# A change to a kernel

A Trainium2 kernel in Tile for eight cores. Each change is traced through the code before it is run; then its result is given, and at the end why.

## The inputs

From the reference program:

~~~python
kernel_name = 'mk_sandwich_d1_jaxref_r4_3895c6'
_drawn_inputs = setup_float32
def setup_float32(seed: int=0):
    np.random.seed(seed)
    _w = jnp.asarray
    def _L0_attn_setup():
        import jax, jax.numpy as jnp
        import numpy as np
        import math
        B, S, D = (4, 512, 256)
        H = 16
        HD = D // H
        DL = 64
        LAMBDA_DECAY = 0.01
        key = jax.random.key(0)
        ks = jax.random.split(key, 8)
        sc = lambda fan_in: 1.0 / math.sqrt(fan_in)
        return {'x': jax.random.normal(ks[0], (B, S, D), dtype=jnp.float32), 'W_q': jax.random.normal(ks[1], (D, D), dtype=jnp.float32) * sc(D), 'W_k': jax.random.normal(ks[2], (D, D), dtype=jnp.float32) * sc(D), 'W_v': jax.random.normal(ks[3], (D, D), dtype=jnp.float32) * sc(D), 'W_o': jax.random.normal(ks[4], (D, D), dtype=jnp.float32) * sc(D), 'W_down_kv': jax.random.normal(ks[5], (D, DL), dtype=jnp.float32) * sc(D), 'W_up_k': jax.random.normal(ks[6], (DL, D), dtype=jnp.float32) * sc(DL), 'W_up_v': jax.random.normal(ks[7], (DL, D), dtype=jnp.float32) * sc(DL)}
    _L0_attn_in = _L0_attn_setup()
    def _L0_ffn_setup():
        import jax, jax.numpy as jnp
        import numpy as np
        HIDDEN = 256
        N_ROUTED = 16
        N_SHARED = 2
        TOP_K = 2
        MID_R = HIDDEN // 4
        MID_S = HIDDEN // 2
        key = jax.random.key(0)
        ks = jax.random.split(key, 8)
        s = 0.02
        return {'x': jax.random.normal(ks[0], (2, 256, HIDDEN), dtype=jnp.float32), 'router_w': jax.random.normal(ks[1], (HIDDEN, N_ROUTED), dtype=jnp.float32) * s, 'wg_r': jax.random.normal(ks[2], (N_ROUTED, HIDDEN, MID_R), dtype=jnp.float32) * s, 'wu_r': jax.random.normal(ks[3], (N_ROUTED, HIDDEN, MID_R), dtype=jnp.float32) * s, 'wd_r': jax.random.normal(ks[4], (N_ROUTED, MID_R, HIDDEN), dtype=jnp.float32) * s, 'wg_s': jax.random.normal(ks[5], (N_SHARED, HIDDEN, MID_S), dtype=jnp.float32) * s, 'wu_s': jax.random.normal(ks[6], (N_SHARED, HIDDEN, MID_S), dtype=jnp.float32) * s, 'wd_s': jax.random.normal(ks[7], (N_SHARED, MID_S, HIDDEN), dtype=jnp.float32) * s}
    _L0_ffn_in = _L0_ffn_setup()
    _d = {'L0_attn_x': _L0_attn_in['x'], 'L0_attn_W_q': _L0_attn_in['W_q'], 'L0_attn_W_k': _L0_attn_in['W_k'], 'L0_attn_W_v': _L0_attn_in['W_v'], 'L0_attn_W_o': _L0_attn_in['W_o'], 'L0_attn_W_down_kv': _L0_attn_in['W_down_kv'], 'L0_attn_W_up_k': _L0_attn_in['W_up_k'], 'L0_attn_W_up_v': _L0_attn_in['W_up_v'], 'L0_ffn_router_w': _L0_ffn_in['router_w'], 'L0_ffn_wg_r': _L0_ffn_in['wg_r'], 'L0_ffn_wu_r': _L0_ffn_in['wu_r'], 'L0_ffn_wd_r': _L0_ffn_in['wd_r'], 'L0_ffn_wg_s': _L0_ffn_in['wg_s'], 'L0_ffn_wu_s': _L0_ffn_in['wu_s'], 'L0_ffn_wd_s': _L0_ffn_in['wd_s']}
    _x0 = _d['L0_attn_x']
    _d['L0_attn_x'] = jax.random.normal(jax.random.fold_in(jax.random.key(0), 1), (2, 2048, 256), dtype=_x0.dtype)
    del _x0
    return _d
def setup_float32(seed=0):
    import zlib
    import numpy as np
    out = dict(_drawn_inputs(seed))
    spreads = {}
    factors = {}
    for name, (base, spread) in spreads.items():
        noise = np.random.default_rng([zlib.crc32(name.encode()), seed]).standard_normal(out[name].shape)
        drawn = base * np.exp(spread * noise) if base else spread * noise
        out[name] = jnp.asarray(drawn.astype(out[name].dtype))
    for name, factor in factors.items():
        out[name] = (out[name] * factor).astype(out[name].dtype)
    return out
def setup_inputs():
    return {k: jnp.asarray(v).astype(jnp.bfloat16) for k, v in setup_float32(0).items()}
~~~

## The kernel

This version passes the check below. Lines that stand in the diff are not repeated here, as marked.

~~~python
import math
from contextlib import ExitStack
import ml_dtypes
import numpy as np
import concourse.bass as bass
from concourse import mybir
F32 = mybir.dt.float32
BF = mybir.dt.bfloat16
U32 = mybir.dt.uint32
ALU = mybir.AluOpType
ACTF = mybir.ActivationFunctionType
AX = mybir.AxisListType
LAM = 0.01
EPS = 1e-5
def input_shard_spec():
# ... lines 16 to 37 stand in the diff
    np_bf = ml_dtypes.bfloat16
    x = ins["L0_attn_x"]
    out = outs[0]
    tab_d = nc.inline_tensor(_tables(), name="facs")
    ident_d = nc.inline_tensor(np.eye(128).astype(np_bf), name="ident_bf")
    identf_d = nc.inline_tensor(np.eye(128).astype(np.float32), name="ident_f32")
    jj, ii = np.meshgrid(np.arange(128), np.arange(128), indexing="ij")
    dm_d = nc.inline_tensor(np.exp(-2 * LAM * np.maximum(jj - ii, 0)).astype(np.float32), name="dmat")
    sel = np.zeros((16, 8, 128), np.float32)
    for m in range(8):
        sel[2 * m, m, :64] = 1
        sel[2 * m + 1, m, 64:] = 1
    sel_d = nc.inline_tensor(sel.reshape(16, 1024).astype(np_bf), name="selmat")
# ... lines 51 to 58 stand in the diff
        pid = nc.sync.partition_id()
        def load_x(r):
            nc.sync.dma_start(
                out=xs[r][:],
                in_=x[0, bass.ds(((pid + r) % 4) * 512, 512), :].rearrange("(a p) d -> p a d", p=128),
            )
        wk = W([128, 2, 256], BF, "wk")
        wv = W([128, 2, 256], BF, "wv")
        wq = W([128, 2, 256], BF, "wq")
        wd = W([128, 2, 64], BF, "wd")
        wuk = W([64, 256], BF, "wuk")
        wuv = W([64, 256], BF, "wuv")
        ident = W([128, 128], BF, "ident")
        identf = W([128, 128], F32, "identf")
        tab = W([128, 12], F32, "tab")
        dm = W([128, 1, 128], F32, "dm")
# ... lines 75 to 85 stand in the diff
        load_x(1)
        nc.sync.dma_start(out=dm[:, 0, :], in_=dm_d[:, :])
        load_x(2)
        load_x(3)
        wo = W([128, 2, 256], BF, "wo")
        rw = W([128, 2, 16], BF, "rw")
        wg = W([128, 2, 1280], BF, "wg")
        wu = W([128, 2, 1280], BF, "wu")
        wdn = W([128, 10, 256], BF, "wdn")
        selt = W([16, 1024], BF, "selt")
        nc.sync.dma_start(out=identf[:], in_=identf_d[:, :])
        nc.sync.dma_start(out=wo[:], in_=ins["L0_attn_W_o"][:, :].rearrange("(k p) n -> p k n", p=128))
        nc.sync.dma_start(out=rw[:], in_=ins["L0_ffn_router_w"][:, :].rearrange("(k p) e -> p k e", p=128))
        for dst, r_, s_ in ((wg, "L0_ffn_wg_r", "L0_ffn_wg_s"), (wu, "L0_ffn_wu_r", "L0_ffn_wu_s")):
            for k in range(2):
                nc.sync.dma_start(
                    out=dst[:, k, 0:1024].rearrange("p (e m) -> p e m", m=64),
                    in_=ins[r_][:, k * 128 : (k + 1) * 128, :].rearrange("e p m -> p e m"),
                )
                nc.sync.dma_start(
                    out=dst[:, k, 1024:1280].rearrange("p (e m) -> p e m", m=128),
                    in_=ins[s_][:, k * 128 : (k + 1) * 128, :].rearrange("e p m -> p e m"),
                )
        nc.sync.dma_start(
            out=wdn[:, 0:8, :],
            in_=ins["L0_ffn_wd_r"][:, :, :].rearrange("e m d -> (e m) d").rearrange("(t p) d -> p t d", p=128),
# ... lines 112 to 134 stand in the diff
            return get
        def dup(ap):
# ... lines 137 to 196 stand in the diff
                    nc.tensor.matmul(
                        p[:, (a % 2) * 256 : (a % 2) * 256 + 256],
                        lhsT=xnT[r][:, k, a * 128 : (a + 1) * 128],
                        rhs=wcv[:, k, :],
# ... lines 201 to 245 stand in the diff
                    cols = slice(kk * 128, kk * 128 + 128)
                    if r == 0:
                        kt = (kp if kk <= a else km)[rows, g, cols]
                    else:
                        kt = ko[rows, g, r - 1, cols]
                    nc.tensor.matmul(
                        s[:, i, cols], lhsT=kt, rhs=qs[rows, g, a * 128 : (a + 1) * 128], start=True, stop=True
                    )
            own = [i for i, (a, g, r, h) in enumerate(t) if r == 0]
            while own:
                n = sum(1 for i in own if t[i][0] == t[own[0]][0])
                a, i = t[own[0]][0], own[0]
                v = s[:, i : i + n, a * 128 : (a + 1) * 128]
                nc.vector.tensor_tensor(v, v, dm[:].to_broadcast([128, n, 128]), op=ALU.mult)
                own = own[n:]
            nc.scalar.activation(pt[:, 0 : len(t), :], s[:, 0 : len(t), :], ACTF.Exp)
# ... lines 262 to 271 stand in the diff
                        rhs=pt[:, i, kk * 128 : (kk + 1) * 128],
                        start=(g, r, kk) == (0, 0, 0),
# ... lines 274 to 279 stand in the diff
                    elif g == 3:
                        done.append((a, [0, 1, 2, 3]))
            return done
        osb = {}
        def norm(a, gs, bk):
            if a not in osb:
                osb[a] = W([128, 256], BF, f"o_{a}")
# ... lines 287 to 292 stand in the diff
            v = p[:, 0 : n * 128].rearrange("p (h d) -> p h d", d=32)
            rc = sb.tile([128, 16], F32, name="rc", tag="rc")
            nc.vector.reciprocal(rc[:, 0 : 4 * n], v[:, :, 16])
            nc.vector.tensor_tensor(
                osb[a][:, g0 * 64 : (g0 + n) * 64].rearrange("p (h d) -> p h d", d=16),
                v[:, :, 0:16],
# ... lines 299 to 332 stand in the diff
            mx = T([128, 1], F32, "mx")
            nc.vector.reduce_max(mx[:], lp, axis=AX.X)
# ... lines 335 to 352 stand in the diff
                nc.vector.tensor_scalar(
                    cb[:, j, :], io16, idf[:, j : j + 1], wt[:, j : j + 1], op0=ALU.is_equal, op1=ALU.mult
# ... lines 355 to 404 stand in the diff
                        rhs=combT[:, :],
# ... lines 406 to 421 stand in the diff
                cc.remote_dma_broadcast_einops(every[:], fin[:], remote_sem=recv, repeat="R p f -> S p R f")
                cc.wait_inc(recv, 16, acquire=[every[:]])
# ... lines 424 to 483 stand in the diff
~~~

## The check

Each version is built for the chip and then run in the instruction-level simulator with its race detector on. The run must end, and the outputs must be finite and agree with the reference within bounds. A version can fail by a data race, a semaphore race, a deadlock, NaN or inf, wrong values, a read of memory that it has not written, or a refusal by the build. The simulator fills memory that was never written with NaN and refuses most reads of bytes that still belong to an earlier tile. Tile gives a tile its slot at its first write; tiles of one tag take their slots in the order in which the code first writes them, while other ready work may be reordered; a deadlock over slots is found when the kernel is built. The race detector takes semaphore waits and drains, with what follows from them, as order. Queue order serves between TensorE's matmuls and transposes, except in the row-tile case below; on another engine it does not order a compute instruction's write after an earlier compute instruction's read, whatever the distance. It also counts as data races, when nothing orders them, two engines on one PSUM bank and 32-partition quadrant, reads included; two matmuls from different row tiles of one tiling mode into one bank and quadrant; and two Pool instructions in which different Q7 cores both read or both write the same 16 partitions, the cores being counted from each operand's start partition. A wait on an engine's compute instruction covers its earlier compute instructions. Most reads of SBUF or PSUM bytes last written under another tensor's name are refused, padding included.

## Change 1, to the kernel above

~~~diff
--- before.py
+++ after.py
@@ -16,22 +16,19 @@
     return {"L0_attn_x": ("core_a", None, None)}
 def _tables():
     t = np.zeros((4, 128, 12), np.float32)
-    dead = (0.0, -200.0)
+    lq = math.log(1.0 / 16.0)
     for c in range(4):
         for p in range(128):
             before = p % 32 < 16
-            lq = math.log(1.0 / 16.0)
-            pairs = [
-                (-LAM, lq) if before else (LAM, -LAM * 511 + lq),
-                (LAM, 0.0) if before else dead,
-                dead if before else (-LAM, LAM * 511),
-            ]
+            row = [-LAM, lq] if before else [LAM, -LAM * 511 + lq]
+            row += [LAM, -LAM * 511] if before else [-LAM, 0.0]
+            row += [math.exp(LAM * 511) if before else 0.0, 0.0 if before else math.exp(LAM * 511)]
             for r in (1, 2, 3):
                 if c + r < 4:
-                    pairs.append(dead if before else (-LAM, -LAM * (512 * r - 511)))
+                    row.append(0.0 if before else math.exp(-LAM * (512 * r - 511)))
                 else:
-                    pairs.append((LAM, -LAM * 512 * (4 - r)) if before else dead)
-            t[c, p] = np.array(pairs, np.float32).ravel()
+                    row.append(math.exp(-LAM * (512 * (4 - r) - 511)) if before else 0.0)
+            t[c, p, : len(row)] = row
     return t
 def kernel(tc, ins, outs):
     nc = tc.nc
@@ -51,8 +48,8 @@
     with ExitStack() as es:
         wp = es.enter_context(tc.sbuf_pool(name="wp", bufs=1))
         sb = es.enter_context(tc.sbuf_pool(name="sb", bufs=2))
-        pp = es.enter_context(tc.sbuf_pool(name="pp", bufs=6))
-        pm = es.enter_context(tc.psum_pool(name="pm", bufs=1))
+        pp = es.enter_context(tc.sbuf_pool(name="pp", bufs=4))
+        pa = es.enter_context(tc.psum_pool(name="pa", bufs=1))
         def W(shape, dt, name):
             return wp.tile(shape, dt, name=name)
         xs = [W([128, 4, 256], BF, f"x{r}") for r in range(4)]
@@ -75,11 +72,11 @@
         load_x(0)
         nc.scalar.dma_start(out=wk[:], in_=ins["L0_attn_W_k"][:, :].rearrange("(k p) d -> p k d", p=128))
         nc.scalar.dma_start(out=wv[:], in_=ins["L0_attn_W_v"][:, :].rearrange("(k p) d -> p k d", p=128))
-        nc.gpsimd.dma_start(out=ident[:], in_=ident_d[:, :])
-        nc.scalar.dma_start(out=wd[:], in_=ins["L0_attn_W_down_kv"][:, :].rearrange("(k p) d -> p k d", p=128))
+        nc.scalar.dma_start(out=ident[:], in_=ident_d[:, :])
         nc.sync.dma_start(
             out=tab[:], in_=tab_d[bass.ds(pid % 4, 1), :, :].rearrange("a p f -> p (a f)")
         )
+        nc.scalar.dma_start(out=wd[:], in_=ins["L0_attn_W_down_kv"][:, :].rearrange("(k p) d -> p k d", p=128))
         nc.scalar.dma_start(out=wq[:], in_=ins["L0_attn_W_q"][:, :].rearrange("(k p) d -> p k d", p=128))
         nc.sync.dma_start(out=wuk[:], in_=ins["L0_attn_W_up_k"][:, :])
         nc.sync.dma_start(out=wuv[:], in_=ins["L0_attn_W_up_v"][:, :])
@@ -112,23 +109,28 @@
         )
         nc.sync.dma_start(out=wdn[:, 8:10, :], in_=ins["L0_ffn_wd_s"][:, :, :].rearrange("n p d -> p n d"))
         nc.sync.dma_start(out=selt[:], in_=sel_d[:, :])
+        es.enter_context(
+            tc.manual_schedule(
+                engines={
+                    mybir.EngineType.PE,
+                    mybir.EngineType.Activation,
+                    mybir.EngineType.DVE,
+                    mybir.EngineType.Pool,
+                }
+            )
+        )
         mhalf = W([128, 4], F32, "mhalf")
         nc.vector.memset(mhalf[:], -0.5)
         io512 = W([128, 512], F32, "io512")
         nc.gpsimd.iota(io512[:], pattern=[[1, 512]], base=0, channel_multiplier=0, allow_small_or_imprecise_dtypes=True)
         io16 = io512[:, 0:16]
-        fac = [W([128, 512], F32, f"fac{i}") for i in range(6)]
-        def make_fac(i):
-            nc.scalar.activation(
-                fac[i][:], io512[:], ACTF.Exp, bias=tab[:, 2 * i + 1 : 2 * i + 2], scale=tab[:, 2 * i : 2 * i + 1]
-            )
+        facq = W([128, 512], F32, "facq")
+        fack = W([128, 512], F32, "fack")
         vs = W([128, 16, 16, 32], BF, "vs")
         qs = W([128, 4, 512], BF, "qs")
         kp = W([128, 4, 512], BF, "kp")
         km = W([128, 4, 512], BF, "km")
         ko = W([128, 4, 3, 512], BF, "ko")
-        def misc(dt=F32):
-            return pm.tile([128, 512 if dt == F32 else 1024], dt, name="m", tag="m")[:]
         def banks(pool):
             def get(dt=F32):
                 return pool.tile([128, 512 if dt == F32 else 1024], dt, name="w", tag="w")[:]
@@ -137,60 +139,76 @@
             p = ap.shape[0]
             n = ap.shape[1] // 16
             return ap.rearrange("p (h d) -> p h d", d=16).unsqueeze(2).to_broadcast([p, n, 2, 16])
-        def stats(blocks, n, name):
-            st = sb.tile([128, n, 6], F32, name=name + "st", tag=f"st{n}")
-            mv = sb.tile([128, n, 2], F32, name=name + "mv", tag=f"mv{n}", bufs=4)
+        def stats(blocks, name):
+            n = len(blocks)
+            st = sb.tile([128, n, 6], F32, name=name + "st", tag=f"st{n}", bufs=4)
+            mv = sb.tile([128, n, 2], F32, name=name + "mv", tag=f"mv{n}", bufs=8)
             for i in range(n):
                 nc.vector.bn_stats(st[:, i, :], blocks[i])
+            for i in range(n):
                 nc.vector.bn_aggr(mv[:, i, :], st[:, i, :])
-            ve = sb.tile([128, n], F32, name=name + "ve", tag=f"ve{n}")
+            ve = sb.tile([128, n], F32, name=name + "ve", tag=f"ve{n}", bufs=4)
             nc.vector.tensor_scalar(ve[:], mv[:, :, 1], EPS, None, op0=ALU.add)
-            rs = sb.tile([128, n], F32, name=name + "rs", tag=f"rs{n}", bufs=4)
+            rs = sb.tile([128, n], F32, name=name + "rs", tag=f"rs{n}", bufs=8)
             nc.gpsimd.tensor_tensor(rs[:], ve[:], mhalf[:, 0:n], op=ALU.pow)
             return mv, rs
-        xnT = [None] * 4
-        def prep_x(r, bk, first):
-            mv, rs = stats([xs[r][:, a, :] for a in range(4)], 4, "x")
-            xn = sb.tile([128, 4, 256], BF, name="xn", tag="xn")
-            for a in range(4):
-                eng = nc.vector if first and a % 2 == 0 else nc.gpsimd
-                eng.tensor_scalar(
-                    xn[:, a, :], xs[r][:, a, :], mv[:, a, 0:1], rs[:, a : a + 1], op0=ALU.subtract, op1=ALU.mult
-                )
-            t = W([128, 2, 512], BF, f"xnT{r}")
+        xns = [W([128, 4, 256], BF, f"xn{r}") for r in range(4)]
+        xnT = [W([128, 2, 512], BF, f"xnT{r}") for r in range(4)]
+        xst = {}
+        def x_stats(r, half):
+            xst[r, half] = stats([xs[r][:, 2 * half + i, :] for i in range(2)], "x")
+        def x_norm(r, a, eng):
+            mv, rs = xst[r, a // 2]
+            i = a % 2
+            eng.tensor_scalar(
+                xns[r][:, a, :], xs[r][:, a, :], mv[:, i, 0:1], rs[:, i : i + 1], op0=ALU.subtract, op1=ALU.mult
+            )
+        def x_trans(r, half, bk, copy):
             p = bk(BF)
             for k in range(2):
-                for a in range(4):
+                for i in range(2):
+                    a = 2 * half + i
                     nc.tensor.transpose(
-                        p[:, k * 512 + a * 128 : k * 512 + (a + 1) * 128], xn[:, a, k * 128 : (k + 1) * 128], ident[:]
+                        p[:, k * 256 + i * 128 : k * 256 + i * 128 + 128], xns[r][:, a, k * 128 : (k + 1) * 128], ident[:]
                     )
-                if first and k == 0:
-                    nc.scalar.copy(t[:, k, :], p[:, k * 512 : (k + 1) * 512])
-                else:
-                    nc.vector.tensor_copy(t[:, k, :], p[:, k * 512 : (k + 1) * 512])
-            xnT[r] = t
+            copy(
+                xnT[r][:, :, half * 256 : half * 256 + 256],
+                p[:, 0:512].rearrange("p (k n) -> p k n", k=2),
+            )
         wck = W([128, 2, 512], BF, "wck")
         wcv = W([128, 2, 256], BF, "wcv")
         wqd = W([128, 2, 512], BF, "wqd")
+        def proj(p, w, r, g, c0, c1):
+            for k in range(2):
+                nc.tensor.matmul(
+                    p[:, 0 : c1 - c0],
+                    lhsT=w[:, k, g * 128 : (g + 1) * 128],
+                    rhs=xnT[r][:, k, c0:c1],
+                    start=k == 0,
+                    stop=k == 1,
+                )
+        def k_out(dst, p, c0, c1, col):
+            nc.vector.scalar_tensor_tensor(
+                dst, p, tab[:, col : col + 1], fack[:, c0:c1], op0=ALU.mult, op1=ALU.mult
+            )
+        def prep_k0(g, bk):
+            p = bk()
+            proj(p, wck, 0, g, 0, 512)
+            k_out(kp[:, g, 0:128], p[:, 0:128], 0, 128, 4)
+            k_out(km[:, g, 128:512], p[:, 128:512], 128, 512, 5)
+        def prep_k0_rest(g, bk):
+            p = bk()
+            proj(p, wck, 0, g, 128, 512)
+            k_out(kp[:, g, 128:512], p[:, 0:384], 128, 512, 4)
         def prep_k(r, g, bk):
             p = bk()
-            for k in range(2):
-                nc.tensor.matmul(
-                    p, lhsT=wck[:, k, g * 128 : (g + 1) * 128], rhs=xnT[r][:, k, :], start=k == 0, stop=k == 1
-                )
-            if r == 0:
-                nc.vector.tensor_tensor(kp[:, g, :], p, fac[1][:], op=ALU.mult)
-                nc.vector.tensor_tensor(km[:, g, :], p, fac[2][:], op=ALU.mult)
-            else:
-                nc.vector.tensor_tensor(ko[:, g, r - 1, :], p, fac[2 + r][:], op=ALU.mult)
-        def prep_q(g, bk):
-            p = bk()
-            for k in range(2):
-                nc.tensor.matmul(
-                    p, lhsT=wqd[:, k, g * 128 : (g + 1) * 128], rhs=xnT[0][:, k, :], start=k == 0, stop=k == 1
-                )
-            nc.vector.tensor_tensor(qs[:, g, :], p, fac[0][:], op=ALU.mult)
-        def prep_v(r, a2, bk):
+            proj(p, wck, r, g, 0, 512)
+            k_out(ko[:, g, r - 1, :], p, 0, 512, 5 + r)
+        def prep_q(g, c0, c1, bk):
+            p = bk()
+            proj(p, wqd, 0, g, c0, c1)
+            nc.vector.tensor_tensor(qs[:, g, c0:c1], p[:, 0 : c1 - c0], facq[:, c0:c1], op=ALU.mult)
+        def prep_v(r, a2, bk, copy):
             p = bk()
             for a in (2 * a2, 2 * a2 + 1):
                 for k in range(2):
@@ -201,45 +219,26 @@
                         start=k == 0,
                         stop=k == 1,
                     )
-            nc.vector.tensor_copy(
+            copy(
                 vs[:, 4 * r + 2 * a2 : 4 * r + 2 * a2 + 2, :, 0:16],
                 p.rearrange("p (a h d) -> p a h d", a=2, d=16),
             )
-        def prep_w(bk):
-            wkvT = W([128, 2, 256], BF, "wkvT")
-            p = bk()
-            for dt_ in range(2):
-                for k in range(2):
-                    o = p[:, dt_ * 256 + k * 128 : dt_ * 256 + (k + 1) * 128]
-                    nc.tensor.matmul(o, lhsT=wk[:, k, dt_ * 128 : (dt_ + 1) * 128], rhs=ident[:], start=True, stop=False)
-                    nc.tensor.matmul(o, lhsT=wv[:, k, dt_ * 128 : (dt_ + 1) * 128], rhs=ident[:], start=False, stop=True)
-            nc.scalar.copy(wkvT[:].rearrange("p a b -> p (a b)"), p)
-            wcT = W([64, 256], BF, "wcT")
-            p = bk()
-            for dt_ in range(2):
-                nc.tensor.matmul(p[0:64, 0:256], lhsT=wd[:, dt_, :], rhs=wkvT[:, dt_, :], start=dt_ == 0, stop=dt_ == 1)
-            nc.scalar.copy(wcT[:], p[0:64, 0:256])
-            for k in range(2):
-                p = bk()
-                nc.tensor.matmul(p, lhsT=wcT[:, k * 128 : (k + 1) * 128], rhs=dup(wuk[:]), start=True, stop=True)
-                nc.scalar.copy(wck[:, k, :], p)
-            p = bk()
-            for k in range(2):
-                nc.tensor.matmul(
-                    p[:, k * 256 : (k + 1) * 256], lhsT=wcT[:, k * 128 : (k + 1) * 128], rhs=wuv[:], start=True, stop=True
-                )
-            nc.scalar.copy(wcv[:].rearrange("p k n -> p (k n)"), p)
         order = []
         for a in range(4):
             if a < 3:
                 order += [(a, g, r, h) for r in range(4) for g in range(4) for h in range(4)]
             else:
                 order += [(a, g, r, h) for g in range(4) for r in range(4) for h in range(4)]
-        tiles = [order[i : i + 3] for i in range(0, len(order), 3)]
+        tiles = []
+        while order:
+            n = 3 - len(tiles) % 2
+            tiles.append(order[:n])
+            order = order[n:]
         accs = {}
-        def qk(ps, t):
-            s = ps.tile([128, 3, 512], F32, name="s", tag="s")
-            pt = pp.tile([128, 3, 512], BF, name="p", tag="p")
+        def qk(ps, t, ti):
+            n = 3 - ti % 2
+            s = ps.tile([128, n, 512], F32, name="s", tag=f"s{n}")
+            pt = pp.tile([128, n, 512], BF, name="p", tag=f"p{n}")
             for kk in range(4):
                 for i, (a, g, r, h) in enumerate(t):
                     rows = slice(32 * h, 32 * h + 32)
@@ -262,10 +261,10 @@
             return pt
         def pv(t, pt):
             done = []
-            for i, (a, g, r, h) in enumerate(t):
-                if a not in accs:
-                    accs[a] = pm.tile([128, 512], F32, name="acc", tag="acc")
-                for kk in range(4):
+            for kk in range(4):
+                for i, (a, g, r, h) in t:
+                    if a not in accs:
+                        accs[a] = pa.tile([128, 512], F32, name="acc", tag="acc")
                     nc.tensor.matmul(
                         accs[a][32 * h : 32 * h + 32, g * 128 : (g + 1) * 128],
                         lhsT=vs[:, 4 * r + kk, 4 * g + h, :],
@@ -274,6 +273,7 @@
                         stop=(r, kk) == (3, 3),
                         skip_group_check=True,
                     )
+            for _, (a, g, r, h) in t:
                 if (r, h) == (3, 3):
                     if a == 3:
                         done.append((a, [g]))
@@ -287,6 +287,7 @@
             g0, n = gs[0], len(gs)
             u = sb.tile([128, 512], F32, name="u", tag="u")
             nc.vector.tensor_copy(u[:, 0 : n * 128], accs[a][:, g0 * 128 : (g0 + n) * 128])
+            yield
             p = bk()
             for i in range(n):
                 nc.tensor.transpose(p[:, i * 128 : (i + 1) * 128], u[:, i * 128 : (i + 1) * 128], identf[:])
@@ -299,34 +300,57 @@
                 rc[:, 0 : 4 * n].unsqueeze(2).to_broadcast([128, 4 * n, 16]),
                 op=ALU.mult,
             )
+            yield
         def post(a, bk, tail):
             def T(shape, dt, name):
                 return W(shape, dt, f"{name}_{a}")
             p = bk(BF)
             for k in range(2):
                 nc.tensor.transpose(p[:, k * 128 : (k + 1) * 128], osb[a][:, k * 128 : (k + 1) * 128], ident[:])
-            oT = sb.tile([128, 2, 128], BF, name="oT", tag="oT")
+            oT = T([128, 2, 128], BF, "oT")
             nc.vector.tensor_copy(oT[:].rearrange("p k n -> p (k n)"), p[:, 0:256])
             yield
             y = bk()[:, 0:256]
             for k in range(2):
                 nc.tensor.matmul(y, lhsT=oT[:, k, :], rhs=wo[:, k, :], start=k == 0, stop=k == 1)
-            mv, rs = stats([y], 1, "y")
-            t0 = sb.tile([128, 256], F32, name="t0", tag="t0")
-            nc.vector.tensor_scalar(t0[:], y, mv[:, 0, 0:1], rs[:, 0:1], op0=ALU.subtract, op1=ALU.mult)
-            add = nc.vector if tail else nc.gpsimd
-            x1 = T([128, 256], F32, "x1")
-            add.tensor_tensor(x1[:], t0[:], xs[0][:, a, :], op=ALU.add)
-            yield
-            mv, rs = stats([x1[:]], 1, "z")
-            x2 = sb.tile([128, 256], BF, name="x2", tag="x2")
-            nc.vector.tensor_scalar(x2[:], x1[:], mv[:, 0, 0:1], rs[:, 0:1], op0=ALU.subtract, op1=ALU.mult)
+            mv1, rs1 = stats([y], "y")
+            yield
+            x1s = T([128, 256], F32, "x1s")
+            nc.vector.scalar_tensor_tensor(x1s[:], y, rs1[:, 0:1], xs[0][:, a, :], op0=ALU.mult, op1=ALU.add)
+            mv, rs = stats([x1s[:]], "z")
+            yield
+            x2 = T([128, 256], BF, "x2")
+            nc.vector.tensor_scalar(x2[:], x1s[:], mv[:, 0, 0:1], rs[:, 0:1], op0=ALU.subtract, op1=ALU.mult)
+            nb = T([128, 1], F32, "nb")
+            nc.vector.tensor_tensor(nb[:], mv1[:, 0, 0:1], rs1[:, 0:1], op=ALU.mult)
+            yield
             p = bk(BF)
             for k in range(2):
                 nc.tensor.transpose(p[:, k * 128 : (k + 1) * 128], x2[:, k * 128 : (k + 1) * 128], ident[:])
             x2T = T([128, 2, 128], BF, "x2T")
             nc.vector.tensor_copy(x2T[:].rearrange("p k n -> p (k n)"), p[:, 0:256])
             yield
+            def mid(w, m, cnt):
+                p = bk()
+                for i in range(cnt):
+                    for k in range(2):
+                        nc.tensor.matmul(
+                            p[:, i * 128 : (i + 1) * 128],
+                            lhsT=w[:, k, (m + i) * 128 : (m + i + 1) * 128],
+                            rhs=x2T[:, k, :],
+                            start=k == 0,
+                            stop=k == 1,
+                        )
+                return p[:, 0 : cnt * 128]
+            def gate(m, cnt):
+                gp = mid(wg, m, cnt)
+                w = cnt * 128
+                th = sb.tile([128, 512], F32, name="th", tag="th")
+                nc.scalar.activation(th[:, 0:w], gp, ACTF.Tanh, scale=0.5)
+                t1 = sb.tile([128, 512], BF, name="t1", tag="t1")
+                nc.vector.scalar_tensor_tensor(t1[:, 0:w], th[:, 0:w], 1.0, gp, op0=ALU.add, op1=ALU.mult)
+                return t1[:, 0:w]
+            hT = T([128, 10, 128], BF, "hT")
             lp = bk()[:, 0:16]
             for k in range(2):
                 nc.tensor.matmul(lp, lhsT=x2T[:, k, :], rhs=rw[:, k, :], start=k == 0, stop=k == 1)
@@ -335,18 +359,26 @@
             e = T([128, 16], F32, "e")
             nc.vector.tensor_scalar(e[:], lp, mx[:, 0:1], None, op0=ALU.subtract)
             nc.scalar.activation(e[:], e[:], ACTF.Exp)
+            t1 = gate(8, 2)
+            yield
+            up = mid(wu, 8, 2)
+            nc.vector.scalar_tensor_tensor(
+                hT[:, 8:10, :].rearrange("p a n -> p (a n)"), t1, 0.5, up, op0=ALU.mult, op1=ALU.mult
+            )
             top = T([128, 8], F32, "top")
             idx = T([128, 8], U32, "idx")
+            sm = T([128, 1], F32, "sm")
+            den = T([128, 1], F32, "den")
+            idf = T([128, 2], F32, "idf")
+            wt = T([128, 2], F32, "wt")
             nc.vector.max_with_indices(top[:], idx[:], e[:])
-            idf = T([128, 2], F32, "idf")
+            nc.vector.reduce_sum(sm[:], e[:], axis=AX.X)
+            nc.vector.reduce_sum(den[:], top[:, 0:2], axis=AX.X)
             nc.vector.tensor_copy(idf[:], idx[:, 0:2])
-            sm = T([128, 1], F32, "sm")
-            nc.vector.reduce_sum(sm[:], e[:], axis=AX.X)
-            den = T([128, 1], F32, "den")
-            nc.vector.reduce_sum(den[:], top[:, 0:2], axis=AX.X)
+            if not tail:
+                yield
             nc.vector.scalar_tensor_tensor(den[:], sm[:], 1e-9, den[:], op0=ALU.mult, op1=ALU.add)
             nc.vector.reciprocal(den[:], den[:])
-            wt = T([128, 2], F32, "wt")
             nc.vector.tensor_scalar(wt[:], top[:, 0:2], den[:, 0:1], 0.5, op0=ALU.mult, op1=ALU.mult)
             cb = T([128, 2, 16], BF, "cb")
             for j in range(2):
@@ -355,50 +387,21 @@
                 )
             comb = T([128, 16], BF, "comb")
             nc.vector.tensor_tensor(comb[:], cb[:, 0, :], cb[:, 1, :], op=ALU.add)
-            yield
-            p = bk(BF)
-            nc.tensor.transpose(p[0:16, 0:128], comb[:], ident[:])
             combT = T([16, 128], BF, "combT")
-            nc.vector.tensor_copy(combT[:], p[0:16, 0:128])
-            yield
-            hT = T([128, 10, 128], BF, "hT")
-            for m, cnt in ((8, 2), (0, 4), (4, 4)):
-                w = cnt * 128
-                gp = bk()
-                for i in range(cnt):
-                    for k in range(2):
-                        nc.tensor.matmul(
-                            gp[:, i * 128 : (i + 1) * 128],
-                            lhsT=wg[:, k, (m + i) * 128 : (m + i + 1) * 128],
-                            rhs=x2T[:, k, :],
-                            start=k == 0,
-                            stop=k == 1,
-                        )
-                th = sb.tile([128, 512], F32, name="th", tag="th")
-                nc.scalar.activation(th[:, 0:w], gp[:, 0:w], ACTF.Tanh, scale=0.5)
-                t1 = sb.tile([128, 512], BF, name="t1", tag="t1")
-                nc.vector.scalar_tensor_tensor(t1[:, 0:w], th[:, 0:w], 1.0, gp[:, 0:w], op0=ALU.add, op1=ALU.mult)
+            yield
+            for m in (0, 4):
+                t1 = gate(m, 4)
+                if m == 0:
+                    p = bk(BF)
+                    nc.tensor.transpose(p[0:16, 0:128], comb[:], ident[:])
+                    nc.vector.tensor_copy(combT[:], p[0:16, 0:128])
                 yield
-                up = bk()
-                for i in range(cnt):
-                    for k in range(2):
-                        nc.tensor.matmul(
-                            up[:, i * 128 : (i + 1) * 128],
-                            lhsT=wu[:, k, (m + i) * 128 : (m + i + 1) * 128],
-                            rhs=x2T[:, k, :],
-                            start=k == 0,
-                            stop=k == 1,
-                        )
-                hv = hT[:, m : m + cnt, :].rearrange("p a n -> p (a n)")
-                if m == 8:
-                    nc.vector.scalar_tensor_tensor(hv, t1[:, 0:w], 0.5, up[:, 0:w], op0=ALU.mult, op1=ALU.mult)
-                    yield
-                    continue
+                up = mid(wu, m, 4)
                 t2 = sb.tile([128, 512], BF, name="t2", tag="t2")
-                nc.vector.tensor_tensor(t2[:, 0:w], t1[:, 0:w], up[:, 0:w], op=ALU.mult)
+                nc.vector.tensor_tensor(t2[:], t1, up, op=ALU.mult)
                 yield
                 cp = bk()
-                for i in range(cnt):
+                for i in range(4):
                     nc.tensor.matmul(
                         cp[:, i * 128 : (i + 1) * 128],
                         lhsT=selt[:, (m + i) * 128 : (m + i + 1) * 128],
@@ -406,16 +409,20 @@
                         start=True,
                         stop=True,
                     )
-                nc.vector.tensor_tensor(hv, t2[:, 0:w], cp[:, 0:w], op=ALU.mult)
+                nc.vector.tensor_tensor(hT[:, m : m + 4, :].rearrange("p a n -> p (a n)"), t2[:], cp, op=ALU.mult)
                 yield
             y = bk()[:, 0:256]
             for j, m in enumerate((8, 9, 0, 1, 2, 3, 4, 5, 6, 7)):
                 nc.tensor.matmul(y, lhsT=hT[:, m, :], rhs=wdn[:, m, :], start=j == 0, stop=j == 9)
-            mv, rs = stats([y], 1, "y")
-            t0 = sb.tile([128, 256], F32, name="t0", tag="t0")
-            nc.vector.tensor_scalar(t0[:], y, mv[:, 0, 0:1], rs[:, 0:1], op0=ALU.subtract, op1=ALU.mult)
+                if j == 5:
+                    yield
+            mv2, rs2 = stats([y], "y")
+            yield
+            t0 = T([128, 256], F32, "t0")
+            nc.vector.scalar_tensor_tensor(t0[:], y, rs2[:, 0:1], x1s[:], op0=ALU.mult, op1=ALU.add)
+            nc.vector.scalar_tensor_tensor(nb[:], mv2[:, 0, 0:1], rs2[:, 0:1], nb[:], op0=ALU.mult, op1=ALU.add)
             fin = T([128, 256], BF, "fin")
-            add.tensor_tensor(fin[:], t0[:], x1[:], op=ALU.add)
+            nc.vector.tensor_scalar(fin[:], t0[:], nb[:, 0:1], None, op0=ALU.subtract)
             every = T([128, 8, 256], BF, "every")
             with tc.collective(replica_groups=[list(range(8))], shared_outs=[every[:]], sems=1) as cc:
                 (recv,) = cc.sems
@@ -424,60 +431,115 @@
             o = out[:, :, :].rearrange("z s d -> (z s) d").rearrange("(r a p) d -> p r a d", r=8, p=128)
             nc.sync.dma_start(out=o[:, :, a, :], in_=every[:])
             yield
-        bg = []
-        with tc.psum_pool(name="pw", bufs=6) as pw:
+        V, S, G = nc.vector, nc.scalar, nc.gpsimd
+        with tc.psum_pool(name="pw", bufs=7) as pw:
             bk = banks(pw)
-            prep_w(bk)
-            nc.scalar.copy(
+            S.activation(fack[:], io512[:], ACTF.Exp, bias=tab[:, 3:4], scale=tab[:, 2:3])
+            S.activation(facq[:], io512[:], ACTF.Exp, bias=tab[:, 1:2], scale=tab[:, 0:1])
+            wkvT = W([128, 2, 256], BF, "wkvT")
+            p = bk()
+            for dt_ in range(2):
+                for k in range(2):
+                    o = p[:, dt_ * 256 + k * 128 : dt_ * 256 + (k + 1) * 128]
+                    nc.tensor.matmul(o, lhsT=wk[:, k, dt_ * 128 : (dt_ + 1) * 128], rhs=ident[:], start=True, stop=False)
+                    nc.tensor.matmul(o, lhsT=wv[:, k, dt_ * 128 : (dt_ + 1) * 128], rhs=ident[:], start=False, stop=True)
+            S.copy(wkvT[:].rearrange("p a b -> p (a b)"), p)
+            x_stats(0, 0)
+            x_stats(0, 1)
+            wcT = W([64, 256], BF, "wcT")
+            p = bk()
+            for dt_ in range(2):
+                nc.tensor.matmul(p[0:64, 0:256], lhsT=wd[:, dt_, :], rhs=wkvT[:, dt_, :], start=dt_ == 0, stop=dt_ == 1)
+            S.copy(wcT[:], p[0:64, 0:256])
+            S.copy(
                 wqd[:].rearrange("p k n -> p (k n)").rearrange("p (h t d) -> p h t d", t=2, d=16),
                 dup(wq[:].rearrange("p k n -> p (k n)")),
             )
-            make_fac(0)
-            make_fac(1)
-            make_fac(2)
-            prep_x(0, bk, True)
-            prep_q(0, bk)
-            prep_k(0, 0, bk)
-            prep_q(1, bk)
-            prep_k(0, 1, bk)
-            nc.gpsimd.memset(vs[:, 0:4, :, 16:32], 1.0)
-            prep_v(0, 0, bk)
-            prep_v(0, 1, bk)
-            for i in (3, 4, 5):
-                make_fac(i)
-        nc.gpsimd.memset(vs[:, 4:16, :, 16:32], 1.0)
-        bg += [(0, lambda: prep_q(2, misc)), (0, lambda: prep_k(0, 2, misc))]
-        bg += [(1, lambda: prep_x(1, misc, False)), (1, lambda: prep_q(3, misc)), (1, lambda: prep_k(0, 3, misc))]
-        for r in (1, 2, 3):
-            at = 5 * r - 2
-            if r > 1:
-                bg.append((at - 1, lambda r=r: prep_x(r, misc, False)))
-            bg.append((at, lambda r=r: prep_k(r, 0, misc)))
-            bg.append((at, lambda r=r: prep_v(r, 0, misc)))
-            bg.append((at, lambda r=r: prep_v(r, 1, misc)))
-            for g in (1, 2, 3):
-                bg.append((at + g, lambda r=r, g=g: prep_k(r, g, misc)))
-        gens = []
-        with tc.psum_pool(name="ps", bufs=2, reuse_waits="tile") as ps:
+            for k in range(2):
+                p = bk()
+                nc.tensor.matmul(p, lhsT=wcT[:, k * 128 : (k + 1) * 128], rhs=dup(wuk[:]), start=True, stop=True)
+                S.copy(wck[:, k, :], p)
+            for a in range(4):
+                x_norm(0, a, V)
+            G.memset(vs[:, 0:4, :, 16:32], 1.0)
+            x_trans(0, 0, bk, S.copy)
+            pv_ = bk()
+            for k in range(2):
+                nc.tensor.matmul(
+                    pv_[:, k * 256 : (k + 1) * 256], lhsT=wcT[:, k * 128 : (k + 1) * 128], rhs=wuv[:], start=True, stop=True
+                )
+            x_trans(0, 1, bk, V.tensor_copy)
+            S.copy(wcv[:].rearrange("p k n -> p (k n)"), pv_)
+            prep_q(0, 0, 128, bk)
+            prep_k0(0, bk)
+            prep_q(1, 0, 128, bk)
+            prep_k0(1, bk)
+            prep_v(0, 0, bk, S.copy)
+            prep_v(0, 1, bk, S.copy)
+        x_stats(1, 0)
+        x_stats(1, 1)
+        for a in range(4):
+            x_norm(1, a, G)
+        G.memset(vs[:, 4:8, :, 16:32], 1.0)
+        bg = []
+        def at(pos, f, *args):
+            bg.append((pos, lambda: f(*args)))
+        with tc.psum_pool(name="ps", bufs=1, reuse_waits="tile") as ps:
+            def bk(dt=F32):
+                return ps.tile([128, 512 if dt == F32 else 1024], dt, name="m", tag="m", bufs=2)[:]
+            at(0, prep_q, 2, 0, 128, bk)
+            at(0, prep_k0, 2, bk)
+            at(1, prep_q, 3, 0, 128, bk)
+            at(2, prep_k0, 3, bk)
+            for r in (1, 2, 3):
+                b = 6.4 * r - 4
+                if r < 3:
+                    def ahead(r=r):
+                        x_stats(r + 1, 0)
+                        x_stats(r + 1, 1)
+                        for a in range(4):
+                            x_norm(r + 1, a, G)
+                        G.memset(vs[:, 4 * (r + 1) : 4 * (r + 2), :, 16:32], 1.0)
+                    at(b + 1.5, ahead)
+                at(b, x_trans, r, 0, bk, V.tensor_copy)
+                at(b + 1, x_trans, r, 1, bk, V.tensor_copy)
+                at(b + 2, prep_k, r, 0, bk)
+                at(b + 3, prep_k, r, 1, bk)
+                at(b + 4, prep_v, r, 0, bk, V.tensor_copy)
+                at(b + 5, prep_v, r, 1, bk, V.tensor_copy)
+                at(b + 5.5, prep_k, r, 2, bk)
+                at(b + 6.4, prep_k, r, 3, bk)
+            for g in range(4):
+                at(21.5 + g, prep_q, g, 128, 512, bk)
+                at(22 + g, prep_k0_rest, g, bk)
+            bg.sort(key=lambda e: e[0])
+            gens = []
             pend = []
+            def chain(*gs):
+                for g_ in gs:
+                    yield from g_
             def drain():
-                for a, gs in pv(*pend.pop(0)):
-                    norm(a, gs, misc)
-                    if a < 3:
-                        gens.append(post(a, misc, False))
+                t, pt = pend.pop(0)
+                for piece in sorted({b[0] for b in t}):
+                    for a, gs in pv([(i, b) for i, b in enumerate(t) if b[0] == piece], pt):
+                        nrm = norm(a, gs, bk)
+                        next(nrm)
+                        gens.append(chain(nrm, post(a, bk, False)) if a < 3 else nrm)
             for ti, t in enumerate(tiles):
+                pend.append((t, qk(ps, t, ti)))
                 while bg and bg[0][0] <= ti:
                     bg.pop(0)[1]()
-                pend.append((t, qk(ps, t)))
+                if gens and next(gens[0], 1) == 1:
+                    gens.pop(0)
+                    if gens:
+                        next(gens[0])
                 if len(pend) > 2:
                     drain()
-                if gens and next(gens[0], 1) == 1:
-                    gens.pop(0)
             while pend:
                 drain()
-        for gen in gens:
-            for _ in gen:
-                pass
-        with tc.psum_pool(name="pt", bufs=6, reuse_waits="tile") as ptail:
+            for gen in gens:
+                for _ in gen:
+                    pass
+        with tc.psum_pool(name="pt", bufs=7, reuse_waits="tile") as ptail:
             for _ in post(3, banks(ptail), True):
                 pass
~~~

### Trace

1. Hunks in order.
 - `_tables`: rows of 9 values instead of 12.
 - Pools: `pp` 6→4 buffers, `pm` becomes `pa` (1 buffer). The `ident` load moves to the scalar queue.
 - `tc.manual_schedule` is entered for PE, Activation, DVE and Pool.
 - Six `fac` tiles become `facq` and `fack`.
 - `stats` is split into two loops, and its tags get 4 or 8 buffers.
 - `xns`/`xnT` are per-r W tiles, transposed by halves.
 - `proj`, `k_out`, `prep_k0`, `prep_k0_rest` are new; `prep_q` takes a column range.
 - Tiles alternate 3 and 2 blocks, tags `s3`/`s2` and `p3`/`p2`.
 - `pv` runs kk outermost; `norm` becomes a generator.
 - `post` carries the shift in `nb`, and its yields move.
 - The driver has new positions, `m` with 2 buffers, and two 7-buffer pools.

2. Factors. Is every product unchanged? `fack` on "before" rows is exp(0.01j − 5.11), on the others exp(−0.01j). Column 4 on "before" is exp(5.11), so `kp` gets exp(0.01j). Column 5 on the rest gives exp(5.11 − 0.01j) for `km`. Column `5 + r` is 6, 7, 8, and `row` holds indices 0 to 8. The wrapped case multiplies exp(0.01j − 5.11) by exp(−0.01(512(4−r) − 511)), which is exp(0.01j − 5.12(4−r)), as before. Dead halves become exact 0 instead of exp(−200). These values match the old ones.

3. `k_out` operands: `p` in PSUM, `tab[:, col]` and `fack` in SBUF, all starting at partition 0. That is one PSUM tensor input, as the Trainium skill's PSUM page allows for VectorE. GpSimd touches only `xs`, `vs`, `ve`, `rs` and `mhalf`, all SBUF.

4. PSUM banks. First phase: `pa` 1 + `pw` 7 = 8. Main phase: 1 + `s3` 3 + `s2` 2 + `m` 2 = 8. Tail: 1 + 7 = 8. Each `m` tile is 2 KiB in either dtype. It fits exactly.

5. Are `kp`, `km`, `qs` written before use? Tile 2j holds blocks 5j..5j+2, tile 2j+1 holds 5j+3 and 5j+4. In each trip `qk` is issued before the `bg` loop, so position x serves tile ceil(x)+1 at the earliest. For a=0, only `qs` columns 0:128, `kp` 0:128 and `km` 128:512 are read. g=2 starts at block 8, tile 3, with both parts issued at trip 0. g=3 starts at block 12, tile 4; `prep_k0, 3` is issued at trip 2. `km` 0:128 is never written, and is never read since `km` needs `kk > a`.

6. Block 64 (a=1) is in tile 25. `prep_q` for g=0 at 21.5 and `prep_k0_rest` at 22 both run in trip 22. g=3 runs in trip 25, while block 76 is in tile 30. `proj(p, wck, 0, g, 128, 512)` fills `p[:, 0:384]`, exactly what `k_out` reads. Closed.

7. Remote shards.
 - r=1, b=2.4: `prep_k` for g=0,1,2,3 runs in trips 5, 6, 8, 9; first use is tiles 6, 8, 9, 11.
 - r=2, b=8.8: trips 11, 12, 15, 16; uses 12, 14, 16, 17.
 - r=3, b=15.2: trips 18, 19, 21, 22; uses 19, 20, 22, 24.
 
 Several margins are one trip, none is zero.

8. `vs`. Tile ti−2 is drained at trip ti, after the `bg` loop. r=1 is first in tile 6, drained at 8, and `prep_v(1,1)` at 7.4 runs in trip 8 before it. r=2: tile 12, drained 14, `prep_v` at 13.8 in trip 14. r=3: block 48 in tile 19, drained 21, `prep_v` at 20.2 in trip 21. The ones at 16:32 are set for slots 0:4, 4:8, then 8:12 and 12:16 by `ahead` in trips 4 and 11. All reads are covered.

9. `pv` order. Does kk-outer let a `start` clear live bits? `start` holds for g=r=kk=0, once per h, and the output occupies quadrant h. A tile's blocks have distinct h, and the g=0, r=0 block is first in its quadrant. The PSUM page limits the clear to bank × written quadrants, so a start for h=3 beside g=1, h=0 leaves quadrant 0 alone. All of these matmuls contract over 128 rows, so no row tiles differ. In `qk` each block keeps bank i for itself, and reuse of the slot waits for the Exp read.

10. Piece handling. Tile 25 holds blocks 63 and 64. `sorted` does a=0 first, then `next(nrm)` copies `accs[0]` to `u`, then a=1 first writes the single `acc` slot. The release is earlier in program order, so no cycle.

11. Does in-order issue with `u` at 2 buffers deadlock in a=3, which makes four `u` tiles? Block 191 is in tile 76, drained at trip 78, which appends the chain of a=2. It advances from trip 79. Yields left: 1 in `norm`, then 17 in `post` (oT, y, x1s, x2, x2T, gate, `if not tail`, comb, six in the m loop, `j == 5`, stats, end). These fill trips 79 to 96. Trip 97 finds it exhausted, pops it, and `next(gens[0])` runs the second half for (3,[0]).

12. The `u` writes of a=3: g=0 ends at block 207, tile 82, trip 84. g=1 ends at 223, tile 89, trip 91. g=2 ends at 239, tile 95, trip 97. In trip 97 the `gens` step precedes `drain`, so the transpose reading g=0's `u` is issued before the third `u` is written. One yield more in `post` would leave, in code order, the readers of both slots behind the third `u` write. Two slots suffice.

13. `m` with 2 buffers: `y` lives across a yield twice. Between the first `y` and its read in `x1s`, and between `j == 5` and `t0`, the generator calls no `bk`. `bg` is empty after trip 25 and the first chain starts at 28. Only `gens[0]` advances, and `norm`'s first half takes no bank. No cycle. `p3`/`p2` have 4 each against at most three pending tiles. `mv1` and `rs1` are overtaken by two later tiles of 8.

14. `post` arithmetic. `x1s` is y·rs1 + x, differing from the old x1 by mv1·rs1 per row, a shift the next normalization removes. `nb` becomes mv2·rs2 + mv1·rs1 and is subtracted from y·rs2 + `x1s`. Same result. `combT` is written in the m=0 gate step, before `cp`. ScalarE's read of `gp` and VectorE's are ordered through `th`. In `wt` the 0.5 stays, and `hT` 8:10 keeps its own 0.5.

15. Engine order across the phases. ACT's first waits are for `tab` and iota, neither needing ACT's later work. ACT's copies follow the matmuls they drain; `x_norm` on Pool follows `pow` on Pool. The collective sits in one step without a yield, with `fin` made earlier by DVE, and every core traces the same order. Nothing printed makes a send depend on a later receive.

16. SBUF: factor tiles fall by 8 KiB, while `xns`, per-a tiles and `pp` add about 14 KiB, giving roughly 180 KiB against about 208. Not near the limit.

17. Weighing. The factor algebra, first uses, bank total and start flags hold. The riskiest access is the third `u` write of a=3 in trip 97; it is closed by `next(gens[0])` standing before `drain()` in the same trip. Next come the one-trip margins of `prep_k`. What remains open is how the manual schedule treats the collective, where the printed lines show no fault. The forecast is a pass.

Verdict before the run: it passes the check (chance of passing: 82 in 100).

### Result

The version passed the check.

## Why change 1 passed

A near version deadlocked:

~~~text
concourse.bass_interp.DeadlockException: Deadlock detected!
Tile acc_1155 (needed by I-1156, InstMatmult from kernel.py::268) is waiting for a slot of tag 'acc' (without tag= or offset=, a tile's tag is its name) of pool 'pa' (bufs=1); all of that tag's slots are held by acc_369.
If the tiles on a line above must be live at the same time, raise bufs= for their tag or give some of them another tag.
Core 0, ins I-1157, InstMatmult from kernel.py::268 deadlocked waiting for instruction I-1156, InstMatmult from kernel.py::268 to start in instruction I-1157
[cut]
~~~

From that version to this one:

~~~diff
--- before.py
+++ after.py
@@ -263,5 +263,5 @@
             done = []
             for kk in range(4):
-                for i, (a, g, r, h) in enumerate(t):
+                for i, (a, g, r, h) in t:
                     if a not in accs:
                         accs[a] = pa.tile([128, 512], F32, name="acc", tag="acc")
@@ -274,5 +274,5 @@
                         skip_group_check=True,
                     )
-            for a, g, r, h in t:
+            for _, (a, g, r, h) in t:
                 if (r, h) == (3, 3):
                     if a == 3:
@@ -520,9 +520,10 @@
                     yield from g_
             def drain():
-                for a, gs in pv(*pend.pop(0)):
-                    if a < 3:
-                        gens.append(chain(norm(a, gs, bk), post(a, bk, False)))
-                    else:
-                        gens.append(norm(a, gs, bk))
+                t, pt = pend.pop(0)
+                for piece in sorted({b[0] for b in t}):
+                    for a, gs in pv([(i, b) for i, b in enumerate(t) if b[0] == piece], pt):
+                        nrm = norm(a, gs, bk)
+                        next(nrm)
+                        gens.append(chain(nrm, post(a, bk, False)) if a < 3 else nrm)
             for ti, t in enumerate(tiles):
                 pend.append((t, qk(ps, t, ti)))
~~~

The easiest place to break is a score tile that spans two values of `a`, because tag `acc` of pool `pa` has one slot. Each `a` has 64 blocks, so tile 25 holds blocks 63 and 64, and tile 76 holds blocks 190, 191 and 192.

With `for kk in range(4)` outermost, the near version walked the whole mixed tile. At kk=0 it wrote the last block of the old `a`, then first-wrote the next accumulator, while kk=1 to 3 of the old `a` stood behind it in PE order. The old accumulator could not be finished, copied or released. That agrees with the message: `acc_1155`, needed by I-1156, waits for the slot held by `acc_369`, and I-1157 waits for I-1156 to start. The message does not name the blocks; tile 25 is the likely one, being the first mixed tile.

In the passing version, `for piece in sorted({b[0] for b in t})` gives `pv` all four kk of the old `a` first. Then `next(nrm)` issues the `tensor_copy` into `u`, the old accumulator's last read, before the next piece writes. Every release therefore precedes the write that needs it.

The deciding rules come from the check, the message and the code: the slot is taken at first write, one slot exists, and the manual schedule keeps PE in code order. Tile found the near version's cycle while building, so nothing reached a chip.

The trace in hindsight. The forecast was right. Step 10 decided it: pieces run in order, and `next(nrm)` frees the slot. It used tile 25 only; tile 76 also mixes two values of `a`.

Step 3 is false where it says that GpSimd touches "only" its five names: `iota` writes `io512`, and `x_norm` on Pool reads `mv` and writes `xns`. These are SBUF tiles too, so no PSUM rule is broken.

Step 13 is false where it says `mv1` and `rs1` are "overtaken by two later tiles of 8": their last read is in `nb`, and only the "z" statistics come between, so one. Step 16 is false in "add about 14 KiB": counting the `sb` tiles that leave, `xns` adds 4, the per-a tiles 4 and `pp` 2, about 10.

Step 12's remark on "One yield more" is not run. The pass settles the doubts about first uses and the collective under the manual schedule for the simulator.

To carry over. When a loop over contraction chunks is moved outside a loop over blocks under a manual schedule that keeps PE in code order, check each group that spans two accumulators of a one-slot tag: no write of the old one, nor its last read, may stand behind the new one's first write or wait for work that does.
